# Completion signalling for the optional neighbour gathers in the Pool queue and for the max reduction that consumes them

A Trainium2 kernel in raw Bass, reviewed for correctness before it was run.

## The reference

~~~python
import numpy as np
import jax
import jax.numpy as jnp
def _softmax(x, axis=-1):
    return jax.nn.softmax(x, axis=axis)
def _gelu(x):
    return jax.nn.gelu(x, approximate=True)
def _silu(x):
    return jax.nn.silu(x)
def _sigmoid(x):
    return jax.nn.sigmoid(x)
def _layernorm(x, axis=-1, eps=1e-05):
    m = jnp.mean(x, axis=axis, keepdims=True)
    v = jnp.var(x, axis=axis, keepdims=True)
    return (x - m) / jnp.sqrt(v + eps)
def _scatter_add(tgt, idx, src, axis=0):
    return tgt.at[idx].add(src)
def _segment_sum(src, seg, n):
    return jax.ops.segment_sum(src, seg, n)
kernel_name = 'mk_adj_preln_d4_adj_r2_fed481'
def setup_inputs(seed: int=0):
    np.random.seed(seed)
    _w = jnp.asarray
    def _rec_inputs():
        import jax
        import jax.numpy as jnp
        _gk = jax.random.key(seed)
        x = -0.0005146 + 1 * jax.random.normal(jax.random.fold_in(_gk, 1), (8, 1024, 128), jnp.float32)
        _a = jax.random.bernoulli(jax.random.fold_in(_gk, 2), 0.00390625, (8, 1024, 1024))
        _a = jnp.logical_or(_a, jnp.swapaxes(_a, -1, -2))
        _a = jnp.logical_or(_a, jnp.eye(1024, dtype=bool))
        adj = _a.astype(jnp.int32)
        return (x, adj)
    x, adj = _rec_inputs()
    def _L0_gnn_setup():
        import jax, jax.numpy as jnp
        import numpy as np
        B, N, C, OUT, S = (4, 1024, 128, 128, 25)
        DENSITY = 0.008
        key = jax.random.key(seed)
        kA, kX, kW = jax.random.split(key, 3)
        A = jax.random.bernoulli(kA, DENSITY, (B, N, N)).astype(jnp.int32)
        X = jax.random.normal(kX, (B, N, C), dtype=jnp.float32)
        W = jax.random.normal(kW, (2 * C, OUT), dtype=jnp.float32) * np.float32(1.0 / np.sqrt(2 * C))
        b = jnp.zeros((OUT,), dtype=jnp.float32)
        return {'A': A, 'X': X, 'W': W, 'b': b}
    _L0_gnn_all = _L0_gnn_setup()
    _L0_gnn_in = {k: v for k, v in _L0_gnn_all.items() if k in ('W', 'b')}
    del _L0_gnn_all
    def _L1_gnn_setup():
        import jax, jax.numpy as jnp
        import numpy as np
        ALPHA = 0.2
        NEG_INF = -9000000000000000.0
        key = jax.random.key(seed)
        k_h, k_adj, k_W, k_a = jax.random.split(key, 4)
        B, N, Din, Dout = (8, 512, 128, 128)
        h = jax.random.normal(k_h, (B, N, Din), dtype=jnp.float32)
        adj = jax.random.randint(k_adj, (B, N, N), 0, 2, dtype=jnp.int32)
        W = jax.random.normal(k_W, (Dout, Din), dtype=jnp.float32) * (1.0 / np.sqrt(Din))
        lim = np.float32(1.414 * np.sqrt(6.0 / (2 * Dout + 1)))
        a = jax.random.uniform(k_a, (2 * Dout, 1), dtype=jnp.float32, minval=-lim, maxval=lim)
        return {'h': h, 'adj': adj, 'W': W, 'a': a}
    _L1_gnn_all = _L1_gnn_setup()
    _L1_gnn_in = {k: v for k, v in _L1_gnn_all.items() if k in ('W', 'a')}
    del _L1_gnn_all
    def _L2_gnn_setup():
        import jax, jax.numpy as jnp
        import numpy as np
        D = 128
        B, N = (16, 512)
        NEG_SLOPE = 0.2
        SCALE = float(np.sqrt(D))
        key = jax.random.key(seed)
        ks = jax.random.split(key, 8)
        s = 1.0 / np.sqrt(D)
        return {'feature': jax.random.normal(ks[0], (B, N, D), dtype=jnp.float32), 'graph': jax.random.randint(ks[1], (B, N, N), 0, 2, dtype=jnp.int32), 'W_w': jax.random.uniform(ks[2], (D, D), jnp.float32, -s, s), 'W_b': jax.random.uniform(ks[3], (D,), jnp.float32, -s, s), 'Q_w': jax.random.uniform(ks[4], (D, D), jnp.float32, -s, s), 'Q_b': jax.random.uniform(ks[5], (D,), jnp.float32, -s, s), 'K_w': jax.random.uniform(ks[6], (D, D), jnp.float32, -s, s), 'K_b': jax.random.uniform(ks[7], (D,), jnp.float32, -s, s)}
    _L2_gnn_all = _L2_gnn_setup()
    _L2_gnn_in = {k: v for k, v in _L2_gnn_all.items() if k in ('W_w', 'W_b', 'Q_w', 'Q_b', 'K_w', 'K_b')}
    del _L2_gnn_all
    def _L3_gnn_setup():
        import jax, jax.numpy as jnp
        import numpy as np
        B, N, D_IN, D_OUT, H = (8, 512, 128, 128, 8)
        HD = D_OUT // H
        ALPHA = 0.2
        key = jax.random.key(seed)
        k1, k2, k3, k4 = jax.random.split(key, 4)
        h = jax.random.normal(k1, (B, N, D_IN), dtype=jnp.float32)
        adj_mask = jax.random.randint(k2, (B, N, N), 0, 2, dtype=jnp.int64)
        idx = jnp.arange(N)
        adj_mask = adj_mask.at[:, idx, idx].set(1)
        lim_W = float(np.sqrt(6.0 / (D_IN + D_OUT)))
        W = jax.random.uniform(k3, (D_IN, D_OUT), minval=-lim_W, maxval=lim_W, dtype=jnp.float32)
        lim_a = float(np.sqrt(6.0 / (2 * HD + 1)))
        a = jax.random.uniform(k4, (2 * HD,), minval=-lim_a, maxval=lim_a, dtype=jnp.float32)
        return {'h': h, 'adj_mask': adj_mask, 'W': W, 'a': a}
    _L3_gnn_all = _L3_gnn_setup()
    _L3_gnn_in = {k: v for k, v in _L3_gnn_all.items() if k in ('W', 'a')}
    del _L3_gnn_all
    return {'x': x, 'adj': adj, 'L0_gnn_W': _L0_gnn_in['W'], 'L0_gnn_b': _L0_gnn_in['b'], 'L1_gnn_W': _L1_gnn_in['W'], 'L1_gnn_a': _L1_gnn_in['a'], 'L2_gnn_W_w': _L2_gnn_in['W_w'], 'L2_gnn_W_b': _L2_gnn_in['W_b'], 'L2_gnn_Q_w': _L2_gnn_in['Q_w'], 'L2_gnn_Q_b': _L2_gnn_in['Q_b'], 'L2_gnn_K_w': _L2_gnn_in['K_w'], 'L2_gnn_K_b': _L2_gnn_in['K_b'], 'L3_gnn_W': _L3_gnn_in['W'], 'L3_gnn_a': _L3_gnn_in['a']}
def reference(x, adj, L0_gnn_W, L0_gnn_b, L1_gnn_W, L1_gnn_a, L2_gnn_W_w, L2_gnn_W_b, L2_gnn_Q_w, L2_gnn_Q_b, L2_gnn_K_w, L2_gnn_K_b, L3_gnn_W, L3_gnn_a):
    import jax
    import jax.numpy as jnp
    def _L0_gnn_ref(A, X, W, b):
        import jax, jax.numpy as jnp
        import numpy as np
        B, N, C, OUT, S = (4, 1024, 128, 128, 25)
        DENSITY = 0.008
        mask = A != 0
        neg_inf = jnp.float32(-jnp.inf)
        pri = -jnp.arange(N, dtype=jnp.float32)
        scores = jnp.where(mask, pri, neg_inf)
        vals, idx = jax.lax.top_k(scores, S)
        valid = vals > neg_inf
        feats = jax.vmap(lambda x, i: x[i])(X, idx)
        feats = jnp.where(valid[..., None], feats, neg_inf)
        agg = feats.max(axis=2)
        degree = mask.sum(axis=-1)
        agg = jnp.where((degree <= S)[..., None], jnp.maximum(agg, 0.0), agg)
        h = jnp.concatenate([X, agg], axis=-1)
        out = jax.nn.relu(jnp.einsum('bnf,fo->bno', h, W) + b)
        return out
    def _L1_gnn_ref(h, adj, W, a):
        import jax, jax.numpy as jnp
        import numpy as np
        ALPHA = 0.2
        NEG_INF = -9000000000000000.0
        Wh = jnp.einsum('bnd,fd->bnf', h, W)
        F_ = Wh.shape[-1]
        a1 = a[:F_, 0]
        a2 = a[F_:, 0]
        src = Wh @ a1
        dst = Wh @ a2
        e = src[:, :, None] + dst[:, None, :]
        e = jnp.where(e > 0, e, ALPHA * e)
        e = jnp.where(adj > 0, e, NEG_INF)
        attention = jax.nn.softmax(e, axis=-1)
        h_prime = jnp.einsum('bij,bjf->bif', attention, Wh)
        return h_prime
    def _L2_gnn_ref(feature, graph, W_w, W_b, Q_w, Q_b, K_w, K_b):
        import jax, jax.numpy as jnp
        import numpy as np
        D = 128
        B, N = (16, 512)
        NEG_SLOPE = 0.2
        SCALE = float(np.sqrt(D))
        h = jnp.einsum('bnd,ed->bne', feature, W_w) + W_b
        q = jnp.einsum('bnd,ed->bne', h, Q_w) + Q_b
        k = jnp.einsum('bnd,ed->bne', h, K_w) + K_b
        e = jnp.einsum('bnd,bmd->bnm', q, k) / SCALE
        e = jnp.where(e >= 0, e, NEG_SLOPE * e)
        e = jnp.where(graph == 0, jnp.float32(-1000000000.0), e)
        a = jax.nn.softmax(e, axis=2)
        out = jax.nn.relu(jnp.einsum('bnm,bmd->bnd', a, h))
        return out
    def _L3_gnn_ref(h, adj_mask, W, a):
        import jax, jax.numpy as jnp
        import numpy as np
        B, N, D_IN, D_OUT, H = (8, 512, 128, 128, 8)
        HD = D_OUT // H
        ALPHA = 0.2
        b, n, _ = h.shape
        Wh = (h @ W).reshape(b, n, H, HD).transpose(0, 2, 1, 3)
        a1, a2 = (a[:HD], a[HD:])
        e1 = jnp.einsum('bhnd,d->bhn', Wh, a1)
        e2 = jnp.einsum('bhnd,d->bhn', Wh, a2)
        e = e1[:, :, :, None] + e2[:, :, None, :]
        mask = adj_mask[:, None, :, :] == 0
        e = jnp.where(mask, -jnp.inf, e)
        e = jnp.where(e >= 0, e, ALPHA * e)
        attn = jax.nn.softmax(e, axis=-1)
        h_prime = jnp.einsum('bhij,bhjd->bhid', attn, Wh)
        return h_prime.transpose(0, 2, 1, 3).reshape(b, n, D_OUT)
    h = jnp.maximum(_layernorm(x, axis=-1), 0.0)
    x = x + _L0_gnn_ref(adj, h, L0_gnn_W, L0_gnn_b)
    h = jnp.maximum(_layernorm(x, axis=-1), 0.0)
    x = x + _L1_gnn_ref(h, adj, L1_gnn_W, L1_gnn_a)
    h = jnp.maximum(_layernorm(x, axis=-1), 0.0)
    x = x + _L2_gnn_ref(h, adj, L2_gnn_W_w, L2_gnn_W_b, L2_gnn_Q_w, L2_gnn_Q_b, L2_gnn_K_w, L2_gnn_K_b)
    h = jnp.maximum(_layernorm(x, axis=-1), 0.0)
    x = x + _L3_gnn_ref(h, adj, L3_gnn_W, L3_gnn_a)
    return x
_drawn_inputs = setup_inputs
def setup_inputs(seed=0):
    import zlib
    import numpy as np
    out = dict(_drawn_inputs(seed))
    spreads = {'L0_gnn_b': (0.0, 0.1)}
    factors = {'L2_gnn_Q_w': 8.0, 'L2_gnn_Q_b': 8.0, 'L2_gnn_K_w': 8.0, 'L2_gnn_K_b': 200.0}
    for name, (base, spread) in spreads.items():
        noise = np.random.default_rng([zlib.crc32(name.encode()), seed]).standard_normal(out[name].shape)
        drawn = base * np.exp(spread * noise) if base else spread * noise
        out[name] = jnp.asarray(drawn.astype(out[name].dtype))
    for name, factor in factors.items():
        out[name] = (out[name] * factor).astype(out[name].dtype)
    return out
~~~

## The kernel before

This version passed the check below.

Parts that the change does not touch are left out, as marked.

~~~python
import concourse.bass as bass
from concourse import mybir
from contextlib import ExitStack
F32 = mybir.dt.float32
BF16 = mybir.dt.bfloat16
I32 = mybir.dt.int32
U32 = mybir.dt.uint32
ALU = mybir.AluOpType
ACT = mybir.ActivationFunctionType
AX = mybir.AxisListType
P = 128
SLOTS = 25
TOP = 32
FEW = 18
SEGMENTS = 8
EPS = 1e-5
SLOPE = 0.2
MASKED = 1.0e9
STEEP = 1.0e20
class Own:
    def __init__(self):
        self.value = 0
# ... lines 23 to 25 left out
def graph_layers_kernel(nc, x, adj, w0, b0, w1, w1_t, a1, ww_t, wb, qw_t, qb, kw_t, kb, w3, a3, out):
    B, N, C = x.shape
    T = N // P
    HALF = T // 2
    HEADS = 8
    HD = C // HEADS
    GAT = [(1, C), (HEADS, HD)]
    WH = C + 2 * HEADS
    SCORE_SCALE = 1.0 / float(C) ** 0.5
    RING = 2
# ... lines 36 to 38 left out
    tables = [nc.dram_tensor(f"feature_table{i}", [N + 1, C], F32, kind="Internal").ap() for i in range(2)]
    table_rows = [table[0:N, :].rearrange("(t p) c -> p t c", p=P) for table in tables]
    with ExitStack() as ctx:
        def sb(name, shape, dt=F32):
            return ctx.enter_context(nc.sbuf_tensor(name, shape, dt))
        def ps(name, shape, dt=F32):
            return ctx.enter_context(nc.psum_tensor(name, shape, dt))
        def sem(name):
            return ctx.enter_context(nc.semaphore(name))
# ... lines 48 to 72 left out
        score = sb("score", [P, N], mybir.dt.float16)
        best_in = sb("best_in", [P, 2, SEGMENTS * 8], mybir.dt.float16)
        vals = sb("vals", [P, 2, TOP])
        flag = sb("flag", [P, 32])
        flag_t = sb("flag_t", [P, 32])
        crowded = sb("crowded", [P, 1], I32)
        many = sb("many", [P, HALF], I32)
        idx = sb("idx", [P, T, TOP], U32)
        gathered = sb("gathered", [P, RING, SLOTS * C])
        n_st = sb("n_st", [P, T, 6])
        n_mv = sb("n_mv", [P, T, 2])
        n_rstd = sb("n_rstd", [P, T])
        n_shift = sb("n_shift", [P, T])
        x1 = sb("x1", [P, T, C])
        xres = sb("xres", [P, T, C])
        h = sb("h", [P, T, C])
        h_t = sb("h_t", [P, N])
        agg_t = sb("agg_t", [P, N])
        st = sb("st", [P, T, 6])
        mv = sb("mv", [P, T, 2])
        rstd = sb("rstd", [P, T])
        shift = sb("shift", [P, T])
        nmask = sb("nmask", [P, T, N], BF16)
        mask_t = sb("mask_t", [P, T, N], BF16)
        pos = sb("pos", [P, 2, T, N], BF16)
        v_words = T * HEADS * 2 * (HD + 1)
        v_sb = sb("v_sb", [P, v_words])
        vp_sb = sb("vp_sb", [P, 3 * v_words], BF16)
        v = [v_sb[:, 0:T * 2 * (C + 1)].rearrange("p (t h w) -> p t h w", t=T, h=1),
             v_sb[:, :].rearrange("p (t h w) -> p t h w", t=T, h=HEADS)]
        vp = [vp_sb[:, 0:T * 6 * (C + 1)].rearrange("p (t h k w) -> p t h k w", t=T, h=1, k=3),
              vp_sb[:, :].rearrange("p (t h k w) -> p t h k w", t=T, h=HEADS, k=3)]
        dmax = sb("dmax", [HEADS, 1])
        dmax_diag = sb("dmax_diag", [HEADS, HEADS])
        dmax_all = sb("dmax_all", [P, HEADS])
        dist = sb("dist", [P, T, HEADS])
        big_dst = sb("big_dst", [P, T, HEADS])
        reach = sb("reach", [P, T, HEADS])
        beta = sb("beta", [P, T, HEADS])
        o1 = sb("o1", [P, 2, 2 * (C + 1)])
        o1_tot = sb("o1_tot", [P, 2, C + 1])
        recip = sb("recip", [P, T, HEADS])
        head_out = v_sb[:, :].rearrange("p (h t w) -> p h t w", h=HEADS, t=T)
        all_out = sb("all_out", [P, T, HEADS, HD + 1])
        pos_f = pos[:, :, :, :].rearrange("p a t n -> p (a t n)").bitcast(F32)
        e_relu = [pos_f[:, i * N:(i + 1) * N] for i in (0, 1)]
        e_sb = [pos_f[:, i * N:(i + 1) * N] for i in (2, 3)]
        p_t = [pos_f[:, i * N:(i + 1) * N] for i in (4, 5)]
        hp_t = pos_f[:, 6 * N:7 * N]
        hp = pos_f[:, 7 * N:8 * N].rearrange("p (t c) -> p t c", t=T)
        q_t = v_sb[:, 0:N]
        k_t = v_sb[:, N:2 * N]
        row_max = sb("row_max", [P, T])
        neg_max = sb("neg_max", [P, T])
        row_sum = sb("row_sum", [P, T])
        o2 = sb("o2", [P, 2, C])
        ps_e = ps("ps_e", [P, 4, 512])
        ps_a = ps("ps_a", [P, 2, 512])
        ps_m = ps("ps_m", [P, 512])
        ps_n = ps("ps_n", [P, 512])
        wide_e = [ps_e[:, 2 * i:2 * i + 2, :].rearrange("p b w -> p (b w)") for i in (0, 1)]
        wide_a = ps_a[:, :, :].rearrange("p b w -> p (b w)")
        tiles_a = wide_a.rearrange("p (t w) -> p t w", t=T)
        mask_ps = [ps_e[:, i, :].bitcast(BF16) for i in range(2)]
        wh_banks = [(0, 3, ps_a[:, 0, :]), (3, 6, ps_a[:, 1, :]), (6, 8, ps_m[:, :])]
        GATHER_SIGNALS = 16 * SLOTS * T // RING
        weights_in = sem("weights_in")
        consts = sem("consts")
        setup_v = sem("setup_v")
        setup_pe = sem("setup_pe")
        x_loaded = sem("x_loaded")
        residual_loaded = sem("residual_loaded")
        requests_begun = sem("requests_begun")
        adj_loaded = [sem(f"adj_loaded{q}") for q in range(4)]
        table_stored = sem("table_stored")
        n_moments = sem("n_moments")
        n_rstd_ready = sem("n_rstd_ready")
        n_shift_ready = sem("n_shift_ready")
        h0_ready = sem("h0_ready")
        h0_turned = sem("h0_turned")
        h0_t_ready = sem("h0_t_ready")
        idx_ready = sem("idx_ready")
        gather_done = [sem(f"gather_done{r}") for r in range(RING)]
        gathers_begun = sem("gathers_begun")
        agg_ready = sem("agg_ready")
        agg_turned = sem("agg_turned")
        agg_t_ready = sem("agg_t_ready")
        linear_done = sem("linear_done")
        x1_ready = sem("x1_ready")
        v_next = sem("v_next")
        nmask_ready = sem("nmask_ready")
        mask_turned = sem("mask_turned")
        mask_t_ready = sem("mask_t_ready")
        moments = sem("moments")
        act_own = sem("act_own")
        rstd_ready = sem("rstd_ready")
        shift_ready = sem("shift_ready")
        h_ready = sem("h_ready")
        h_turned = sem("h_turned")
        h_t_ready = sem("h_t_ready")
        wh_done = sem("wh_done")
        dst_done = sem("dst_done")
        diag_ready = sem("diag_ready")
        dmax_spread = sem("dmax_spread")
        dist_ready = sem("dist_ready")
        exps_ready = sem("exps_ready")
        v_ready = sem("v_ready")
        part_ready = sem("part_ready")
        rest_ready = sem("rest_ready")
        parts_done = sem("parts_done")
        src_spread = sem("src_spread")
        ramp_ready = sem("ramp_ready")
        pos_ready = sem("pos_ready")
        out1_done = sem("out1_done")
        o1_ready = sem("o1_ready")
        x2_ready = sem("x2_ready")
        hp_t_done = sem("hp_t_done")
        hp_t_ready = sem("hp_t_ready")
        qk_done = sem("qk_done")
        qk_ready = sem("qk_ready")
        hp_done = sem("hp_done")
        hp_ready = sem("hp_ready")
        scores_done = sem("scores_done")
        relu_ready = sem("relu_ready")
        masking_begun = sem("masking_begun")
        masked_ready = sem("masked_ready")
        neg_max_ready = sem("neg_max_ready")
        probs_ready = sem("probs_ready")
        probs_turned = sem("probs_turned")
        probs_t_ready = sem("probs_t_ready")
        out2_done = sem("out2_done")
        x3_ready = sem("x3_ready")
        all_done = sem("all_done")
        all_ready = sem("all_ready")
        head_done = sem("head_done")
        head_ready = sem("head_ready")
        x4_ready = sem("x4_ready")
        stored = sem("stored")
        v_att = sem("v_att")
        slots_cleared = sem("slots_cleared")
        v_search = sem("v_search")
        N_WEIGHTS = 14 * 16
        ZERO_ROWS = 2 * 16
        AGG_TURN, AGG_COPY, AGG_LINEAR = (0, 4), (2, 6), (2, 6)
        FAR_NORM = 3
        block = ctx.enter_context(nc.Block())
        @block.sync
        def _(sp):
            loads = [(w0_sb[:, :, :], w0.rearrange("(k p) o -> p k o", p=P)),
                     (b0_sb[:, :], b0.rearrange("(a n) -> a n", a=1)),
                     (w1_sb[:, :], w1), (wcat[0][:, 0:C], w1_t),
                     (a1_sb[:, :], a1),
                     (ww_sb[:, :], ww_t), (qw_sb[:, :], qw_t), (kw_sb[:, :], kw_t),
                     (wb_row[:, :], wb.rearrange("(a n) -> a n", a=1)),
                     (cols[:, 0:1], wb.rearrange("(p a) -> p a", a=1)),
                     (cols[:, 1:2], qb.rearrange("(p a) -> p a", a=1)),
                     (cols[:, 2:3], kb.rearrange("(p a) -> p a", a=1)),
                     (wcat[1][:, 0:C], w3), (a3_sb[:, :], a3)]
            def load_x(nb):
                sp.dma_start(xin[:, :, :], x_d[nb]).then_inc(x_loaded, 16)
            def load_adj(nb, q):
                sp.dma_start(adj_sb[:, 2 * q:2 * q + 2, :], adj_d[nb, :, 2 * q:2 * q + 2, :])\
                    .then_inc(adj_loaded[q], 16)
            def load_adj_next(nb):
                for q in range(4):
                    sp.wait_ge(nmask_ready, nb * T - T + 2 * q + 2)
                    sp.sem_inc(requests_begun, 1)
                    load_adj(nb, q)
            def load_x_next(nb):
                sp.wait_ge(h0_ready, nb * T)
                sp.sem_inc(requests_begun, 1)
                load_x(nb)
            def load_residual(nb, first):
                if not first:
                    sp.wait_ge(x2_ready, nb * T)
                    sp.sem_inc(requests_begun, 1)
                sp.dma_start(x1[:, :, :], x_d[nb]).then_inc(residual_loaded, 16)
            def store_table(nb, parity, first=False):
                sp.wait_ge(h0_ready, nb * T + T)
                sp.sem_inc(requests_begun, 1)
                if not first:
                    sp.wait_ge(agg_ready, nb * T - T)
                    sp.sem_inc(requests_begun, 1)
                sp.dma_start(table_rows[parity], h0[:, :, :]).then_inc(table_stored, 16)
            def store_out(b):
                sp.wait_ge(x4_ready, b + 1)
                sp.sem_inc(requests_begun, 1)
                sp.dma_start(out_d[b], xres[:, :, :]).then_inc(stored, 16)
            load_x(0)
            for q in range(4):
                load_adj(0, q)
            for dst, src in loads:
                sp.dma_start(dst, src).then_inc(weights_in, 16)
            load_residual(0, True)
            sp.wait_ge(consts, 1)
            for table in tables:
                sp.dma_start(table[N:N + 1, :], zero_row[:, :]).then_inc(stored, 16)
            store_table(0, 0, True)
            load_x_next(1)
            load_adj_next(1)
            store_table(1, 1, True)
            with sp.Fori(0, B - 3, 2) as even:
                for parity in range(2):
                    b = even + parity
                    load_x_next(b + 2)
                    load_residual(b + 1, False)
                    load_adj_next(b + 2)
                    store_table(b + 2, parity)
                    store_out(b)
            load_residual(B - 1, False)
            store_out(B - 2)
            store_out(B - 1)
            sp.wait_ge(stored, ZERO_ROWS + B * 16)
        @block.gpsimd
        def _(pool):
            pool.memset(zero_row[:, :], 0.0).then_inc(consts, 1)
            pool.memset(ident[:, :], 0.0).then_inc(consts, 1)
            pool.memset(ones[:, :], 1.0).then_inc(consts, 1)
            pool.memset(flag[:, :], 0.0).then_inc(consts, 1)
            pool.memset(eps_sb[:, :], EPS).then_inc(consts, 1)
            pool.iota(pri_i[:, :], [[-1, N]], base=N, channel_multiplier=0).then_inc(consts, 1)
            pool.wait_ge(consts, 6)
            pool.affine_select(out=ident[:, :], in_=ident[:, :], compare_op=ALU.not_equal, fill=1.0,
                               base=0, pattern=[[-1, P]], channel_multiplier=1).then_inc(consts, 1)
            def gathers(nb, parity, first):
                pool.wait_ge(table_stored, nb * 16 + 16)
                for t in range(T):
                    pool.wait_ge(idx_ready, nb * HALF + t // 2 + 1)
                    if not (first and t < RING):
                        pool.wait_ge(agg_ready, nb * T + t + 1 - RING)
                    pool.sem_inc(gathers_begun, 1)
                    def gather(slots):
                        for s in slots:
                            pool.indirect_dma_start(
                                out=gathered[:, t % RING, s * C:(s + 1) * C], out_offset=None, in_=tables[parity],
                                in_offset=bass.IndirectOffsetOnAxis(ap=idx[:, t, s:s + 1], axis=0),
                            ).then_inc(gather_done[t % RING], 16)
                    gather(range(FEW))
                    more = sum(pool.value_load(many[k + t % 2:k + t % 2 + 1, t // 2:t // 2 + 1], min_val=0, max_val=N)
                               for k in range(0, P, 32))
                    with pool.If(more > 0):
                        gather(range(FEW, SLOTS))
                    with pool.Else():
                        pool.memset(gathered[:, t % RING, FEW * C:SLOTS * C], 0.0).then_inc(slots_cleared, 1)
                        pool.wait_ge(slots_cleared, 1)
                        pool.inc_swdge_sem([gather_done[t % RING]], [16 * (SLOTS - FEW)], mode="add")
                        pool.sem_clear(slots_cleared)
            pool.wait_ge(stored, ZERO_ROWS)
            gathers(0, 0, True)
            with pool.Fori(0, B - 3, 2) as even:
                for parity in (1, 0):
                    gathers(even + 2 - parity, parity, False)
            gathers(B - 1, 1, False)
        @block.scalar
        def _(act):
            act.preload_act_table_set("natural_log_exp_and_others")
            def deviation(mv_, rstd_, b, mom, rr, k, per):
                act.wait_ge(mom, b * per + k + 1)
                act.activation(rstd_[:, :], mv_[:, :, 1], ACT.Ln, bias=eps_sb[:, 0:1]).then_inc(act_own, own.one())
                act.wait_ge(act_own, own.value)
                act.activation(rstd_[:, :], rstd_[:, :], ACT.Exp, scale=-0.5).then_inc(rr, 1)
            def normalise(src, dst, rstd_, shift_, b, rr, sr, ready, k, per):
                act.wait_ge(rr, b * per + k + 1)
                act.wait_ge(sr, b * per + k + 1)
                for t in range(T):
                    act.activation(dst[:, t, :], src[:, t, :], ACT.Relu, bias=shift_[:, t:t + 1],
                                   scale=rstd_[:, t:t + 1]).then_inc(ready, 1)
            def next_deviation(nb):
                deviation(n_mv, n_rstd, nb, n_moments, n_rstd_ready, 0, 1)
            def next_norm(nb, first):
                if not first:
                    act.wait_ge(table_stored, nb * 16)
                normalise(xin, h0, n_rstd, n_shift, nb, n_rstd_ready, n_shift_ready, h0_ready, 0, 1)
            def next_turn_features(nb):
                for f in range(2):
                    act.wait_ge(h0_turned, nb * 2 + f + 1)
                    act.activation(h0_t[:, f * 512:f * 512 + 512], (ps_n, ps_m)[f][:, :], ACT.Copy)\
                        .then_inc(h0_t_ready, 1)
            def next_turn(nb, f):
                act.wait_ge(agg_turned, nb * 2 + f + 1)
                act.activation(agg_t[:, f * 512:f * 512 + 512], ps_n[:, :], ACT.Copy)\
                    .then_inc(agg_t_ready, 1)
            def norm(b, layer):
                deviation(mv, rstd, b, moments, rstd_ready, layer, 3)
                normalise(xres if layer else x1, h, rstd, shift, b, rstd_ready, shift_ready, h_ready, layer, 3)
            def turn(b, layer):
                for f in range(2):
                    act.wait_ge(h_turned, b * 6 + 2 * layer + f + 1)
                    act.activation(h_t[:, f * 512:f * 512 + 512], ps_a[:, f, :] if layer else (ps_n, ps_m)[f][:, :],
                                   ACT.Copy).then_inc(h_t_ready, 1)
            def exps(b, g):
                H, Fd = GAT[g]
                act.wait_ge(dist_ready, b * 2 + g + 1)
                act.activation(v[g][:, :, :, Fd], dist[:, :, 0:H], ACT.Exp)
                act.activation(v[g][:, :, :, 2 * Fd + 1], dist[:, :, 0:H], ACT.Exp, scale=SLOPE)
                act.activation(beta[:, :, 0:H], reach[:, :, 0:H], ACT.Relu).then_inc(act_own, own.one())
                act.wait_ge(act_own, own.value)
                act.activation(beta[:, :, 0:H], beta[:, :, 0:H], ACT.Exp, scale=SLOPE - 1.0)\
                    .then_inc(exps_ready, 1)
            def split(b, g, k):
                if k == 0:
                    act.wait_ge(v_ready, b * 2 + g + 1)
                else:
                    act.wait_ge(rest_ready, b * 2 + g + 1)
                act.activation(vp[g][:, :, :, k, :], v[g], ACT.Copy).then_inc(part_ready, 1)
            def ramps(b, g, head, js):
                k = head if g == 0 else 1 + head
                act.wait_ge(src_spread, b * (1 + HEADS) + k + 1)
                if g and head >= 2:
                    act.wait_ge(head_done, b * HEADS + head - 1)
                for j in js:
                    act.activation(pos[:, head % 2, j, :], wide_e[head % 2 if g else 1], ACT.Relu,
                                   bias=big_dst[:, j, head:head + 1], scale=STEEP).then_inc(ramp_ready, 1)
            def turn_mask(b, j):
# ... lines 387 to 389 left out
            def attention(b, has_next, has_far):
# ... lines 391 to 457 left out
                act.wait_ge(act_own, own.value)
                act.sem_clear(act_own)
            own = Own()
            act.wait_ge(consts, 7)
# ... lines 462 to 471 left out
            act.wait_ge(act_own, own.value)
            act.sem_clear(act_own)
            with act.Fori(0, B - 2) as b:
                attention(b, True, True)
# ... lines 476 to 478 left out
        def _(pe):
# ... lines 480 to 544 left out
            def attention(b, has_next, has_far):
# ... lines 546 to 556 left out
                W = C + 1
# ... lines 558 to 614 left out
                W = HD + 1
# ... lines 616 to 660 left out
        def _(dve):
# ... lines 662 to 673 left out
                return dve.scalar_tensor_tensor(out=score[:, :], in0=adj_sb[:, t, :], scalar=0.0, in1=pri_i[:, :],
                                                op0=ALU.not_equal, op1=ALU.mult)
            def segment_tops(nb, own, q, i):
                if own.value:
                    dve.wait_ge(v_next, own.value)
                if i == 0:
                    dve.wait_ge(adj_loaded[q], nb * 16 + 16)
                score_of(2 * q + i).then_inc(v_next, own.one())
                dve.wait_ge(v_next, own.value)
                for g in range(SEGMENTS):
                    width = N // SEGMENTS
                    last = dve.max(best_in[:, i, 8 * g:8 * g + 8], score[:, width * g:width * g + width])
                last.then_inc(v_next, own.one())
            def over_rows(own, out):
                dve.wait_ge(v_next, own.value)
                dve.transpose(flag_t[:, :], flag[:, :]).then_inc(v_next, own.one())
                dve.wait_ge(v_next, own.value)
                dve.tensor_reduce(out, flag_t[:, :], AX.X, ALU.max).then_inc(v_next, own.one())
            def settle_crowds(own, q):
                dve.wait_ge(v_next, own.value)
                dve.tensor_reduce(flag[:, 0:1], best_in[:, :, 7:SEGMENTS * 8:8], AX.XY, ALU.max)\
                    .then_inc(v_next, own.one())
                over_rows(own, crowded[:, :])
                dve.wait_ge(v_next, own.value)
                crowds = sum(dve.value_load(crowded[k:k + 1, 0:1], min_val=0, max_val=N) for k in range(0, P, 32))
                with dve.If(crowds > 0):
                    searched = Own()
                    for i in range(2):
                        score_of(2 * q + i).then_inc(v_search, searched.one())
                        dve.memset(best_in[:, i, TOP:], 0.0)
                        dve.wait_ge(v_search, searched.value)
                        for r in range(TOP // 8):
                            best = best_in[:, i, 8 * r:8 * r + 8]
                            dve.max(best, score[:, :]).then_inc(v_search, searched.one())
                            dve.wait_ge(v_search, searched.value)
                            if r < TOP // 8 - 1:
                                dve.tensor_copy(vals[:, i, 8 * r:8 * r + 8], best).then_inc(v_search, searched.one())
                                dve.wait_ge(v_search, searched.value)
                                dve.match_replace(score[:, :], vals[:, i, 8 * r:8 * r + 8], score[:, :], 0.0)\
                                    .then_inc(v_search, searched.one())
                                dve.wait_ge(v_search, searched.value)
                    dve.sem_clear(v_search)
            def tops(own, q):
                for i in range(2):
                    for r in range(TOP // 8):
                        best = vals[:, i, 8 * r:8 * r + 8]
                        dve.max(best, best_in[:, i, :]).then_inc(v_next, own.one())
                        dve.wait_ge(v_next, own.value)
                        if r < TOP // 8 - 1:
                            dve.match_replace(best_in[:, i, :], best, best_in[:, i, :], 0.0)\
                                .then_inc(v_next, own.one())
                            dve.wait_ge(v_next, own.value)
                dve.tensor_scalar(idx[:, 2 * q:2 * q + 2, :], vals[:, :, :], -1.0, float(N), ALU.mult, ALU.add)
                dve.tensor_copy(flag[:, 0:2], vals[:, :, FEW]).then_inc(v_next, own.one())
                over_rows(own, many[:, q:q + 1])
                dve.wait_ge(v_next, own.value)
                dve.sem_inc(idx_ready, 1)
            def top(nb, own, q, part):
                if part < 2:
                    segment_tops(nb, own, q, part)
                if part == 1:
                    settle_crowds(own, q)
                if part == 2:
                    tops(own, q)
            def reduce(nb, t):
                dve.wait_ge(gather_done[t % RING], nb * GATHER_SIGNALS + 16 * SLOTS * (t // RING + 1))
                dve.tensor_reduce(agg[:, t, :], gathered[:, t % RING, :].rearrange("p (s c) -> p c s", s=SLOTS),
                                  AX.X, ALU.max).then_inc(agg_ready, 1)
            def next_finish(nb, f):
                dve.wait_ge(linear_done, nb * 2 + f + 1)
                dve.wait_ge(residual_loaded, nb * 16 + 16)
                s = slice(HALF * f, HALF * f + HALF)
                dve.scalar_tensor_tensor(out=x1[:, s, :], in0=ps_n[:, :].rearrange("p (t c) -> p t c", c=C),
                                         scalar=0.0, in1=x1[:, s, :], op0=ALU.max, op1=ALU.add)\
                    .then_inc(x1_ready, 1)
            def spread_max(b, g):
                H, Fd = GAT[g]
                dve.wait_ge(dst_done, b * 2 + g + 1)
                dve.tensor_reduce(dmax[0:H, :], wide_e[1][0:H, :], AX.X, ALU.max).then_inc(v_att, ch.one())
                dve.wait_ge(v_att, ch.value)
                dve.tensor_scalar(dmax_diag[0:H, 0:H], ident[0:H, 0:H], dmax[0:H, 0:1], None, ALU.mult)\
                    .then_inc(diag_ready, 1)
            def values(b, g):
                H, Fd = GAT[g]
                dve.wait_ge(dmax_spread, b * 2 + g + 1)
                dve.tensor_copy(dmax_all[:, 0:H], ps_n[:, 0:H]).then_inc(v_att, ch.one())
                dve.wait_ge(v_att, ch.value)
                dve.wait_ge(wh_done, b * 2 + g + 1)
                for t0, t1, bank in wh_banks:
                    node = bank[:, 0:(t1 - t0) * WH].rearrange("p (t w) -> p t w", w=WH)
                    src, dst = node[:, :, C:C + H], node[:, :, C + H:C + 2 * H]
                    top_d = dmax_all[:, 0:H].unsqueeze(1).broadcast_to([P, t1 - t0, H])
                    dve.tensor_tensor(reach[:, t0:t1, 0:H], src, top_d, ALU.add)
                    dve.tensor_scalar(big_dst[:, t0:t1, 0:H], dst, STEEP, None, ALU.mult)
                    last = dve.tensor_tensor(dist[:, t0:t1, 0:H], dst, top_d, ALU.subtract)
                last.then_inc(dist_ready, 1)
                dve.wait_ge(exps_ready, b * 2 + g + 1)
                for t0, t1, bank in wh_banks:
                    wh = bank[:, 0:(t1 - t0) * WH].rearrange("p (t w) -> p t w", w=WH)[:, :, 0:C]
                    for half in range(2):
                        at = half * (Fd + 1)
                        vt = v[g][:, t0:t1, :, :]
                        if H == 1:
                            e = vt[:, :, 0, at + Fd:at + Fd + 1].broadcast_to([P, t1 - t0, Fd])
                            last = dve.tensor_tensor(vt[:, :, 0, at:at + Fd], wh, e, ALU.mult)
                        else:
                            e = vt[:, :, :, at + Fd:at + Fd + 1].broadcast_to([P, t1 - t0, H, Fd])
                            last = dve.tensor_tensor(vt[:, :, :, at:at + Fd],
                                                     wh.rearrange("p t (h f) -> p t h f", h=H), e, ALU.mult)
                last.then_inc(v_ready, 1)
            def split(b, g):
                dve.wait_ge(part_ready, b * 4 + 2 * g + 1)
                dve.wait_ge(v_ready, b * 2 + g + 1)
                dve.tensor_tensor(v[g], v[g], vp[g][:, :, :, 0, :], ALU.subtract).then_inc(rest_ready, 1)
            def split_last(b, g):
                dve.wait_ge(part_ready, b * 4 + 2 * g + 2)
                dve.tensor_tensor(vp[g][:, :, :, 2, :], v[g], vp[g][:, :, :, 1, :], ALU.subtract)\
                    .then_inc(parts_done, 1)
            def positive(b, g, head, j):
                k = head if g == 0 else 1 + head
                dve.wait_ge(ramp_ready, b * T * (1 + HEADS) + k * T + j + 1)
                here = pos[:, head % 2, j, :]
                cut = dve.tensor_tensor(here, here, mask_t[:, j, :], ALU.min)
                if g:
                    cut.then_inc(pos_ready, 1)
                else:
                    cut.then_inc(v_att, ch.one())
                    dve.wait_ge(v_att, ch.value)
                    dve.tensor_tensor(pos[:, 1, j, :], mask_t[:, j, :], here, ALU.subtract).then_inc(pos_ready, 1)
            def combine1(b, t):
                W = C + 1
# ... lines 805 to 808 left out
                dve.scalar_tensor_tensor(out=tot, in0=o[:, W:2 * W], scalar=beta[:, t, 0:1], in1=o[:, 0:W],
                                         op0=ALU.mult, op1=ALU.add).then_inc(v_att, ch.one())
                dve.wait_ge(v_att, ch.value)
                dve.reciprocal(recip[:, t, 0:1], tot[:, C:W]).then_inc(v_att, ch.one())
                dve.wait_ge(v_att, ch.value)
                dve.scalar_tensor_tensor(out=xres[:, t, :], in0=tot[:, 0:C], scalar=recip[:, t, 0:1],
                                         in1=x1[:, t, :], op0=ALU.mult, op1=ALU.add).then_inc(x2_ready, 1)
            def masked_max(b, t):
                dve.wait_ge(relu_ready, b * T + t + 1)
                if t >= 2:
                    dve.wait_ge(probs_turned, b * T + t - 1)
                dve.sem_inc(masking_begun, 1)
                dve.tensor_tensor_reduce(out=e_sb[t % 2], in0=wide_e[t % 2], in1=e_relu[t % 2], scale=1.0,
                                         scalar=-3.0e38, op0=ALU.add, op1=ALU.max,
                                         accum_out=row_max[:, t:t + 1]).then_inc(masked_ready, 1)
                dve.wait_ge(masked_ready, b * T + t + 1)
                dve.tensor_scalar(neg_max[:, t:t + 1], row_max[:, t:t + 1], -1.0, None, ALU.mult)\
                    .then_inc(neg_max_ready, 1)
            def combine2(b, t):
# ... lines 828 to 832 left out
                dve.wait_ge(v_att, ch.value)
                dve.tensor_tensor(xres[:, t, :], xres[:, t, :], o2[:, t % 2, :], ALU.add)\
                    .then_inc(x3_ready, 1)
            def sum_all(b, t):
                dve.wait_ge(all_done, b * T + t + 1)
                W = HD + 1
                dve.tensor_reduce(all_out[:, t, :, :],
                                          ps_m[:, 0:3 * HEADS * W].rearrange("p (h k w) -> p h w k", h=HEADS, k=3),
                                          AX.X, ALU.add).then_inc(v_att, ch.one())
                dve.wait_ge(v_att, ch.value)
                dve.sem_inc(all_ready, 1)
            def sum_head(b, head):
                dve.wait_ge(head_done, b * HEADS + head + 1)
                W = 2 * (HD + 1)
                dve.tensor_reduce(head_out[:, head, :, :],
                                  tiles_a[:, :, 0:3 * W].rearrange("p t (k w) -> p t w k", k=3),
                                  AX.X, ALU.add).then_inc(head_ready, 1)
            def combine3(b):
                W = HD + 1
# ... lines 852 to 858 left out
                dve.wait_ge(v_att, ch.value)
                dve.tensor_tensor(a, a, plus, ALU.add).then_inc(v_att, ch.one())
                dve.wait_ge(v_att, ch.value)
                dve.reciprocal(recip[:, :, :], a[:, :, :, HD]).then_inc(v_att, ch.one())
# ... lines 863 to 866 left out
                res = xres[:, :, :].rearrange("p t (h f) -> p t h f", h=HEADS)
                dve.tensor_tensor(res, n, res, ALU.add)\
                    .then_inc(x4_ready, 1)
            def mask_rows(nb, t):
                if t % 2 == 0:
                    dve.wait_ge(adj_loaded[t // 2], nb * 16 + 16)
                dve.tensor_scalar(nmask[:, t, :], adj_sb[:, t, :], 0.0, -1.0, ALU.not_equal, ALU.add)\
                    .then_inc(nmask_ready, 1)
            def next_moments(nb, own):
# ... lines 876 to 884 left out
            def attention(b, has_next, has_far):
# ... lines 886 to 971 left out
                dve.wait_ge(v_att, ch.value)
                dve.sem_clear(v_att)
                if has_next:
                    dve.wait_ge(v_next, nxt.value)
                    dve.sem_clear(v_next)
            ch = None
            dve.wait_ge(consts, 7)
# ... lines 979 to 983 left out
            for k in range(2):
# ... lines 985 to 987 left out
                dve.wait_ge(sv, 4 + 2 * k)
                dve.tensor_reduce(wcat[1][:, C + k * HEADS:C + (k + 1) * HEADS], a3_prod[:, :, :], AX.X, ALU.add)\
                    .then_inc(sv, 1)
                dve.wait_ge(sv, 5 + 2 * k)
# ... lines 992 to 1017 left out
            dve.wait_ge(v_next, nxt0.value)
            dve.sem_clear(v_next)
            with dve.Fori(0, B - 2) as b:
                attention(b, True, True)
            attention(B - 2, True, False)
            attention(B - 1, False, False)
_OUT = (8, 1024, 128)
def kernel(**inputs):
# ... lines 1026 to 1041 left out
    for name, a in laid.items():
        a = np.ascontiguousarray(a)
        arrays[f"in_{name}"] = a
        args.append(nc.dram_tensor(f"in_{name}", a.shape, mb.dt.from_np(a.dtype), kind="ExternalInput").ap())
    args.append(nc.dram_tensor("out_x", _OUT, mb.dt.float32, kind="ExternalOutput").ap())
# ... lines 1047 to 1050 left out
~~~

## The change

The first 18 neighbour slots of each row tile are always gathered; slots 18 to 24 are gathered only when some row has more than 18 neighbours, and are otherwise zeroed. The change keeps `gather_done` for the first group alone and gives the optional group its own DMA semaphore, `more_done`, whose expected count the Pool queue keeps in a register. Both branches then report through one step of `rest_done` per tile. The Pool queue no longer has to wait for the memset and add a synthetic increment to a SWDGE semaphore.

~~~diff
--- before.py
+++ after.py
@@ -134,9 +134,9 @@
         wide_a = ps_a[:, :, :].rearrange("p b w -> p (b w)")
         tiles_a = wide_a.rearrange("p (t w) -> p t w", t=T)
         mask_ps = [ps_e[:, i, :].bitcast(BF16) for i in range(2)]
         wh_banks = [(0, 3, ps_a[:, 0, :]), (3, 6, ps_a[:, 1, :]), (6, 8, ps_m[:, :])]
-        GATHER_SIGNALS = 16 * SLOTS * T // RING
+        GATHER_SIGNALS = 16 * FEW * T // RING
         weights_in = sem("weights_in")
         consts = sem("consts")
         setup_v = sem("setup_v")
         setup_pe = sem("setup_pe")
@@ -152,8 +152,10 @@
         h0_turned = sem("h0_turned")
         h0_t_ready = sem("h0_t_ready")
         idx_ready = sem("idx_ready")
         gather_done = [sem(f"gather_done{r}") for r in range(RING)]
+        more_done = sem("more_done")
+        rest_done = sem("rest_done")
         gathers_begun = sem("gathers_begun")
         agg_ready = sem("agg_ready")
         agg_turned = sem("agg_turned")
         agg_t_ready = sem("agg_t_ready")
@@ -208,9 +210,8 @@
         head_ready = sem("head_ready")
         x4_ready = sem("x4_ready")
         stored = sem("stored")
         v_att = sem("v_att")
-        slots_cleared = sem("slots_cleared")
         v_search = sem("v_search")
         N_WEIGHTS = 14 * 16
         ZERO_ROWS = 2 * 16
         AGG_TURN, AGG_COPY, AGG_LINEAR = (0, 4), (2, 6), (2, 6)
@@ -300,25 +301,27 @@
                     pool.wait_ge(idx_ready, nb * HALF + t // 2 + 1)
                     if not (first and t < RING):
                         pool.wait_ge(agg_ready, nb * T + t + 1 - RING)
                     pool.sem_inc(gathers_begun, 1)
-                    def gather(slots):
+                    def gather(slots, done):
                         for s in slots:
                             pool.indirect_dma_start(
                                 out=gathered[:, t % RING, s * C:(s + 1) * C], out_offset=None, in_=tables[parity],
                                 in_offset=bass.IndirectOffsetOnAxis(ap=idx[:, t, s:s + 1], axis=0),
-                            ).then_inc(gather_done[t % RING], 16)
-                    gather(range(FEW))
+                            ).then_inc(done, 16)
+                    gather(range(FEW), gather_done[t % RING])
                     more = sum(pool.value_load(many[k + t % 2:k + t % 2 + 1, t // 2:t // 2 + 1], min_val=0, max_val=N)
                                for k in range(0, P, 32))
                     with pool.If(more > 0):
-                        gather(range(FEW, SLOTS))
+                        gather(range(FEW, SLOTS), more_done)
+                        pool.reg_add(more_count, more_count, 16 * (SLOTS - FEW))
+                        pool.wait_ge(more_done, more_count)
+                        pool.sem_inc(rest_done, 1)
                     with pool.Else():
-                        pool.memset(gathered[:, t % RING, FEW * C:SLOTS * C], 0.0).then_inc(slots_cleared, 1)
-                        pool.wait_ge(slots_cleared, 1)
-                        pool.inc_swdge_sem([gather_done[t % RING]], [16 * (SLOTS - FEW)], mode="add")
-                        pool.sem_clear(slots_cleared)
+                        pool.memset(gathered[:, t % RING, FEW * C:SLOTS * C], 0.0).then_inc(rest_done, 1)
             pool.wait_ge(stored, ZERO_ROWS)
+            more_count = pool.alloc_register("more_count")
+            pool.reg_mov(more_count, 0)
             gathers(0, 0, True)
             with pool.Fori(0, B - 3, 2) as even:
                 for parity in (1, 0):
                     gathers(even + 2 - parity, parity, False)
@@ -735,9 +738,10 @@
                     settle_crowds(own, q)
                 if part == 2:
                     tops(own, q)
             def reduce(nb, t):
-                dve.wait_ge(gather_done[t % RING], nb * GATHER_SIGNALS + 16 * SLOTS * (t // RING + 1))
+                dve.wait_ge(gather_done[t % RING], nb * GATHER_SIGNALS + 16 * FEW * (t // RING + 1))
+                dve.wait_ge(rest_done, nb * T + t + 1)
                 dve.tensor_reduce(agg[:, t, :], gathered[:, t % RING, :].rearrange("p (s c) -> p c s", s=SLOTS),
                                   AX.X, ALU.max).then_inc(agg_ready, 1)
             def next_finish(nb, f):
                 dve.wait_ge(linear_done, nb * 2 + f + 1)
~~~

## The check

The check is the build for the chip, then a run in the instruction-level simulator with its race detector on. The run must end, and the outputs must be finite and agree with the reference within bounds. The ways it can end:

A. it passes
B. a data race: two accesses to the same memory (SBUF, PSUM or DRAM) that nothing orders, a PSUM bank conflict among them
C. a semaphore race: a wait that different increments can meet, or an increment or clear that is not ordered with a wait and can change what the wait sees
D. deadlock or hang: instructions wait on each other for ever, whether the build finds the cycle, the simulator stops, or the run times out
E. NaN or inf turns up in an output or on the way
F. wrong values: finite, but they differ from the reference by more than the check allows
G. a read of memory that was never written or still holds another tile's data, or an access out of bounds
H. the build refuses the kernel: no space, an operand or instruction that the hardware rules do not allow, or a check of the builder such as low-precision accumulation
I. the chip stops the program with an error

## The review, before the run

**Counts on `gather_done`.** Each tile adds 18 · 16 = 288 to its ring semaphore. `GATHER_SIGNALS = 16 * FEW * T // RING` is 1152, which is four tiles of 288. The wait `nb * GATHER_SIGNALS + 16 * FEW * (t // RING + 1)` therefore always asks for the full total of every gather so far on that ring slot. The next gathers on the slot start only after `agg_ready` reports the earlier reduce, so no later DMA can fill in for an unfinished one.

**Counts on `more_done`.** Only the optional gathers raise it, by 7 · 16 = 112 per crowded tile. `reg_add(more_count, more_count, 16 * (SLOTS - FEW))` runs in the same branch, so the wait asks for everything issued so far. The most it can reach is 64 · 112 = 7168, below the 12800 that `gather_done` reached before. The Pool queue waits only for its own DMAs, which need nothing further from another engine, so no cycle appears.

**The register.** `more_count` is set to 0 before the first `gathers` call, outside the `Fori`, and updated in place. It goes to `wait_ge` as a register, not as an expression derived from one, so the usual hazard of a stale cached value should not arise. Register-valued waits already occur in the kernel, since `nb` depends on the loop variable. The closures resolve because `more_count` is assigned before `gathers` runs. A builder objection to this form is a small risk.

**Counts on `rest_done`.** Each tile takes exactly one branch and adds exactly 1. The reduce waits for `nb * T + t + 1`, up to 64, and nothing clears the semaphore.

**Data behind `rest_done`.** In the `If` branch the Pool queue waits for the gathers and then runs `sem_inc`, so the increment follows the landed data. In the `Else` branch the increment is on the memset itself and fires when the zeros are written. All 25 slots are written before `tensor_reduce` reads them.

**Least trusted place.** `rest_done` is raised in two ways: by completion of a Pool memset, and by `pool.sem_inc(rest_done, 1)`, which is a sequencer action. The Trainium skill's PSUM page says that an increment on a sequencer instruction does not mean earlier engine work has completed. Take tile t sparse and tile t+1 crowded. The wait `agg_ready >= nb * T + t + 2 - RING` for tile t+1 covers reduce t-1, not memset t, so no explicit semaphore places memset t before that `sem_inc`.

The pattern does occur. Mean degree is about 9, and P(degree ≥ 19) is about 0.0016 per row, so roughly 18% of tiles, 11 or 12 of 64, are crowded. Between the two increments the Pool queue issues 18 gathers, reads `many`, issues seven more and waits for those seven to land. All the gathers pass through the Pool queue after the memset, so the early increment cannot realistically overtake it. Both increments also come from one queue in program order. A detector that demands an explicit edge between memset completion and `sem_inc` could still report a semaphore race. The reverse order is safe: after a crowded tile, the next memset is dispatched after the `sem_inc`.

**Ring slot reuse.** Memset or gathers for t+2 overwrite the slot of t only after `agg_ready` reports reduce t, which waited for both semaphores of tile t.

**`many`, `idx` and the tables.** The value loads and optional gathers precede the tile's `rest_done` step; the first gathers are covered by `gather_done`. DVE rewrites `idx` and `many`, and SP rewrites the table, only behind reduces that consumed those signals.

**Removed semaphore.** All uses of `slots_cleared` in the gather code go with its declaration, and the semaphore total rises by one.

**Numerics.** The reduction reads the same 25 slots and the same zeros as before, so results should not change.

The one doubtful ordering is held by queue order and by a long DMA wait, which makes a pass the likelier outcome.

A 0.63, B 0.04, C 0.19, D 0.03, E 0.01, F 0.02, G 0.01, H 0.06, I 0.01.

Forecast: A

## The result

The version failed with a semaphore race.

~~~text
SemaphoreRace: Pool (I-766) increments semaphore 122:rest_done from 3 to 4 and is not ordered after DVE (I-10498)'s wait for it >= 3, which can be met by Pool (I-640) (incremented it to 3) and also by this update: on hardware the wait may pass after either.
~~~

## The repair

A later version passed the same check. Against the failing version:

~~~diff
--- before.py
+++ after.py
@@ -148,19 +148,19 @@
         n_moments = sem("n_moments")
         n_rstd_ready = sem("n_rstd_ready")
         n_shift_ready = sem("n_shift_ready")
         h0_ready = sem("h0_ready")
         h0_turned = sem("h0_turned")
         h0_t_ready = sem("h0_t_ready")
         idx_ready = sem("idx_ready")
         gather_done = [sem(f"gather_done{r}") for r in range(RING)]
         more_done = sem("more_done")
-        rest_done = sem("rest_done")
+        rest_done = [sem(f"rest_done{r}") for r in range(RING)]
         gathers_begun = sem("gathers_begun")
         agg_ready = sem("agg_ready")
         agg_turned = sem("agg_turned")
         agg_t_ready = sem("agg_t_ready")
         linear_done = sem("linear_done")
         x1_ready = sem("x1_ready")
         v_next = sem("v_next")
         nmask_ready = sem("nmask_ready")
         mask_turned = sem("mask_turned")
@@ -309,21 +309,22 @@
                                 in_offset=bass.IndirectOffsetOnAxis(ap=idx[:, t, s:s + 1], axis=0),
                             ).then_inc(done, 16)
                     gather(range(FEW), gather_done[t % RING])
                     more = sum(pool.value_load(many[k + t % 2:k + t % 2 + 1, t // 2:t // 2 + 1], min_val=0, max_val=N)
                                for k in range(0, P, 32))
                     with pool.If(more > 0):
                         gather(range(FEW, SLOTS), more_done)
                         pool.reg_add(more_count, more_count, 16 * (SLOTS - FEW))
                         pool.wait_ge(more_done, more_count)
-                        pool.sem_inc(rest_done, 1)
+                        pool.sem_inc(rest_done[t % RING], 1)
                     with pool.Else():
-                        pool.memset(gathered[:, t % RING, FEW * C:SLOTS * C], 0.0).then_inc(rest_done, 1)
+                        pool.memset(gathered[:, t % RING, FEW * C:SLOTS * C], 0.0)\
+                            .then_inc(rest_done[t % RING], 1)
             pool.wait_ge(stored, ZERO_ROWS)
             more_count = pool.alloc_register("more_count")
             pool.reg_mov(more_count, 0)
             gathers(0, 0, True)
             with pool.Fori(0, B - 3, 2) as even:
                 for parity in (1, 0):
                     gathers(even + 2 - parity, parity, False)
             gathers(B - 1, 1, False)
         @block.scalar
@@ -734,19 +735,19 @@
             def top(nb, own, q, part):
                 if part < 2:
                     segment_tops(nb, own, q, part)
                 if part == 1:
                     settle_crowds(own, q)
                 if part == 2:
                     tops(own, q)
             def reduce(nb, t):
                 dve.wait_ge(gather_done[t % RING], nb * GATHER_SIGNALS + 16 * FEW * (t // RING + 1))
-                dve.wait_ge(rest_done, nb * T + t + 1)
+                dve.wait_ge(rest_done[t % RING], nb * (T // RING) + t // RING + 1)
                 dve.tensor_reduce(agg[:, t, :], gathered[:, t % RING, :].rearrange("p (s c) -> p c s", s=SLOTS),
                                   AX.X, ALU.max).then_inc(agg_ready, 1)
             def next_finish(nb, f):
                 dve.wait_ge(linear_done, nb * 2 + f + 1)
                 dve.wait_ge(residual_loaded, nb * 16 + 16)
                 s = slice(HALF * f, HALF * f + HALF)
                 dve.scalar_tensor_tensor(out=x1[:, s, :], in0=ps_n[:, :].rearrange("p (t c) -> p t c", c=C),
                                          scalar=0.0, in1=x1[:, s, :], op0=ALU.max, op1=ALU.add)\
                     .then_inc(x1_ready, 1)
~~~

## Why

**The fault.** One semaphore, `rest_done`, carried a step for every tile, raised in one branch by the memset's completion and in the other by `sem_inc`, while the ring lets two tiles be in progress at once. The lines are `rest_done = sem("rest_done")`, the two increments in the `If` and `Else` branches, and `dve.wait_ge(rest_done, nb * T + t + 1)`.

**The arithmetic of the message.**
- The wait for 3 is `nb * 8 + t + 1 = 3`, which only `nb` = 0, `t` = 2 gives. It stands before the reduce of tile 2.
- Each tile adds exactly 1 and nothing clears the semaphore. Counted in Pool program order, the step from 2 to 3 (I-640) is tile 2's and the step from 3 to 4 (I-766) is tile 3's.
- Tile 3 is held by `pool.wait_ge(agg_ready, nb * T + t + 1 - RING)`, which is 0 + 3 + 1 - 2 = 2. That asks only for the reduces of tiles 0 and 1.
- DVE's wait for tile 2 comes after the reduce of tile 1. Tile 3's step may therefore come before that wait has passed.

Tiles 0 and 1 have supplied 2 by then. The wait for 3 needs one more step, and either tile 2's or tile 3's will do. If tile 3's counted first, DVE would reduce `gathered[:, 0, :]` on a signal that speaks for ring slot 1. The tool reports this choice between two increments, not a wrong value.

**The repair.** It declares one `rest_done` per ring slot, points both increments at `rest_done[t % RING]`, and waits for `nb * (T // RING) + t // RING + 1`. Consecutive steps on one semaphore now belong to tiles t and t + 2.

Tile t + 2 waits for `agg_ready` at `nb * T + t + 1`, so the reduce of tile t has completed, and that reduce follows DVE's wait on the same engine. For example, tile 2 waits for 2 on `rest_done[0]`, and the next step there is tile 4's, behind `agg_ready >= 3`. Across trips, tile 0 of the next `nb` asks for `nb * 8 + 7`, which covers tile 6.

Only one outstanding increment can meet each wait. This is a cure: tile 3's step can no longer count for tile 2. Every line of the repair serves this apart from the line break in the memset. `more_done`, `more_count` and the `FEW` counts are unchanged in the passing version, as is the mixture of `sem_inc` and memset completion.

**Not settled.** The instruction numbers do not tell which branch tiles 2 and 3 took. Tile 1's step is likewise not held behind tile 0's wait, nor tile 2's behind tile 1's, yet the message names 3 and 4. Whether the kind of the two increments or the timing of the run decided that is not shown. Whether the checker would accept one shared `rest_done` with increments of one kind only was not run.

## On a chip

Harm is possible in principle if tile 2 takes the memset and tile 3 the `sem_inc`: the Trainium skill's PSUM page says a sequencer action does not wait for earlier engine work to complete, and its GPSIMD page says consecutive Pool instructions are no barrier between the Q7 cores. DVE could then reduce slots that are not yet zeroed. The 18 gathers and the wait on seven more between the two steps make that unlikely, and nothing shown demonstrates it on a chip.

## The review in hindsight

The review named the right place and put C second at 0.19, but forecast A. It worked out that the wait for tile t+1 "covers reduce t-1, not memset t", which is a missing order here: the message says that DVE's wait can be met by tile 2's step and also by tile 3's. It allowed that a detector demanding an explicit edge could still report a race, but it judged a pass likelier, partly on timing: "the early increment cannot realistically overtake it". A race detector judges ordering edges, and a long DMA wait is not an edge between the memset's completion and `sem_inc`. The other support, "Both increments also come from one queue in program order", was assumed to count as an order although the review had just said that one of the two is only a sequencer action.

It also framed the risk as memset against `sem_inc` and did not ask the more general question: which increments can arrive before DVE's wait for tile t has passed. With t = 2 the gate on tile 3 is `agg_ready >= 2`, and the wait on DVE comes after that reduce. The neighbouring wait on `gather_done[t % RING]` showed the contrast before any run. The review itself observed for that semaphore that "no later DMA can fill in for an unfinished one", and did not apply the same test to the single `rest_done`.

The counts and the reuse of ring slots were right. The repair left the counts on `gather_done` and `more_done` alone and changed the count on `rest_done` to suit one semaphore per slot.

## What to carry to other kernels

When a change adds a completion semaphore to a ring buffer, ask for each wait which later increments may arrive before it has passed. If the producer may run even one slot ahead of that wait, consider one semaphore per slot, and check that the slot's free signal orders the next increment on it after the wait. Right totals do not answer this question, and neither does an argument from how long something takes. Take extra care where one semaphore is raised both by an engine instruction's completion and by a sequencer action.
